# A change to a kernel

A Trainium2 kernel in raw Bass. Each change is traced through the code before it is run; then its result is given, and at the end why.

## The inputs

From the reference program:

~~~python
kernel_name = 'mk_xattn_ffn_d1_seqx_r8_60aa10'
~~~

The reference program's inputs, by name, type and shape:

~~~text
x: float32 [32, 64, 256]
ctx_2048: float32 [32, 64, 256]
mask_BxS2_ik0: int32 [32, 64]
L0_xattn_Wq: float32 [256, 256]
L0_xattn_bq: float32 [256]
L0_xattn_Wk: float32 [256, 256]
L0_xattn_bk: float32 [256]
L0_xattn_Wv: float32 [256, 256]
L0_xattn_bv: float32 [256]
L0_xattn_Wo: float32 [256, 256]
L0_xattn_bo: float32 [256]
L0_xattn_ln_gamma: float32 [256]
L0_xattn_ln_beta: float32 [256]
L0_xattn_residual_scale: float32 []
L0_ffn_gate_w: float32 [8, 256]
L0_ffn_wd: float32 [8, 64, 256]
L0_ffn_bd: float32 [8, 64]
L0_ffn_wu: float32 [8, 256, 64]
L0_ffn_bu: float32 [8, 256]
L0_ffn_ws_d: float32 [64, 256]
L0_ffn_bs_d: float32 [64]
L0_ffn_ws_u: float32 [256, 64]
L0_ffn_bs_u: float32 [256]
~~~

## The kernel

This version passes the check below. Parts that the changes do not touch are left out, as marked.

~~~python
import numpy as np
import concourse.bass as bass
from concourse import mybir
from contextlib import ExitStack
B, S, H = 32, 64, 256
NH, HD = 16, 16
NE, BOT = 8, 64
TOK = B * S
P = 128
KT = H // P
CH = 256
NCH = TOK // CH
TPC = CH // P
BPC = CH // S
PAIRS = NH // 2
# ... lines 16 to 21 stand in the diff
E_HI = float(np.exp(50.0))
E_LO = float(np.exp(-50.0))
# ... lines 24 to 31 stand in the diff
    with es:
        def sb(name, shape, dt=f32):
            return es.enter_context(nc.sbuf_tensor(name, shape, dt))
# ... lines 35 to 53 stand in the diff
        rs_in, rs, rs2 = sb("rs_in", [P, 1]), sb("rs", [P, 1]), sb("rs2", [P, 1])
        x_sb = sb("x_sb", [P, NCH * TPC * H])
        y_sb = sb("y_sb", [P, NCH * TPC * H])
        ctx_sb = sb("ctx_sb", [P, KT, CH])
# ... lines 58 to 61 left out
        ht_sb = sb("ht_sb", [P, KT, CH])
        qt_sb, kt_sb = sb("qt_sb", [P, KT, CH]), sb("kt_sb", [P, KT, CH])
        qbd = sb("qbd", [P, 2, KT, 2, PPH, CH])
        vbd = sb("vbd", [P, BPC, PAIRS, 2, HD])
# ... lines 66 to 72 left out
        mean_o, coef_d = sb("mean_o", [P, NCH * TPC]), sb("coef_d", [P, NCH * TPC])
        st2, mv2 = sb("st2", [P, TPC, 6]), sb("mv2", [P, TPC, 2])
# ... lines 75 to 103 stand in the diff
        p_nm1, p_nm2, mvo_free = sem("p_nm1"), sem("p_nm2"), sem("mvo_free")
# ... lines 105 to 110 stand in the diff
                                                    sem("ctxn_ready"), sem("o_psum"))
        t_ready, statso_raw, statso = sem("t_ready"), sem("statso_raw"), sem("statso")
        p_veo, p_pwo, xb_ready, coef_o = sem("p_veo"), sem("p_pwo"), sem("xb_ready"), sem("coef_o")
        u_ready, y_ready, stats2_raw, stats2 = (sem("u_ready"), sem("y_ready"), sem("stats2_raw"),
                                                sem("stats2"))
        p_ve2, p_pw2, coef2 = sem("p_ve2"), sem("p_pw2"), sem("coef2")
        h2_ready, t2_psum, h2t_ready = sem("h2_ready"), sem("t2_psum"), sem("h2t_ready")
        sg_psum, lg_ready, lt_psum, lt_ready = (sem("sg_psum"), sem("lg_ready"), sem("lt_psum"),
                                                sem("lt_ready"))
        m8_ready, i8_ready, dl_ready, e2_ready, eq_ready = (sem("m8_ready"), sem("i8_ready"),
                                                            sem("dl_ready"), sem("e2_ready"),
                                                            sem("eq_ready"))
        s12_ready, r1_ready, r2_ready, w_ready, comb_ready = (sem("s12_ready"), sem("r1_ready"),
# ... lines 124 to 129 stand in the diff
            return buf[:, bass.ds((c * TPC + t) * H, H)]
        def chunk(buf, c):
            return buf[:, bass.ds(c * TPC * H, TPC * H)]
        def held(engine, value):
            return value if isinstance(value, int) else engine.snap(engine.to_reg(value))
        def wait_alone(engine, signal, value, passed):
            engine.wait_ge(passed, 1)
            engine.wait_ge(signal, value)
        block = es.enter_context(nc.Block())
        @block.sync
        def _(sp):
            def load_ctx(c):
                src = ctx_t[0] if isinstance(c, int) and c == 0 else ctx_t[bass.ds(c, 1)]
                if not (isinstance(c, int) and c == 0):
# ... lines 144 to 150 stand in the diff
                        nc.sync.dma_start(qbd[r:r + HD, slot, :, par, j, :],
                                          qt_sb[r:r + HD, :, :]).then_inc(qbd_in, 16)
# ... lines 153 to 175 stand in the diff
            prepare(NCH - 1, 1)
            with nc.sync.Fori(0, NCH) as j:
                sp.wait_ge(out_ready, j + 1)
                nc.sync.dma_start(out[bass.ds(j * CH, CH), :].rearrange("(t p) d -> p t d", p=P),
                                  chunk(y_sb, j).rearrange("p (t d) -> p t d", d=H)).then_inc(stored, 16)
            sp.wait_ge(stored, 16 * NCH)
        @block.tensor
# ... lines 183 to 197 stand in the diff
                    for k in range(KT):
# ... lines 199 to 211 stand in the diff
                    for par in range(2):
# ... lines 213 to 228 left out
            def project_out(c):
                pe.wait_ge(ctxn_ready, c + 1)
                for t in range(TPC):
                    for k in range(KT):
                        done = matmul(b_o[:, t * H:(t + 1) * H], ctxn[:, k, t * P:(t + 1) * P],
# ... lines 234 to 246 stand in the diff
                    transpose_h(c + 1)
                scores(1, slot)
                if nxt:
                    queries(c + 1)
# ... lines 251 to 263 stand in the diff
                    values(c + 1)
# ... lines 265 to 269 left out
            def transpose_h2(c):
                pe.wait_ge(h2_ready, c + 1)
                for k in range(KT):
# ... lines 273 to 284 stand in the diff
                for t in range(TPC):
                    done = nc.tensor.transpose(b_gt[:, CH + t * NE:CH + (t + 1) * NE],
                                               lg_sb[BOT:SG, t * P:(t + 1) * P], ident[BOT:SG, BOT:SG])
                done.then_inc(lt_psum, 1)
# ... lines 289 to 363 stand in the diff
                act.wait_ge(coef1, c + 1)
                for t in range(TPC):
                    done = nc.scalar.activation(h_sb[:, t, :], tile(x_sb, c, t), ACT.Identity,
                                                bias=nmr1[:, t:t + 1], scale=rstd1[:, t:t + 1])
                done.then_inc(h_ready, 1)
            def take_ht(c):
                act.wait_ge(t_psum, c + 1)
# ... lines 371 to 392 stand in the diff
                nc.scalar.activation(e_sb[:, b % 2, :], b_s[b % 2][:, :], ACT.Exp,
                                     scale=SCORE_SCALE).then_inc(e_ready, 1)
            def attend(c, nxt, after):
                exp(c, 0)
                if nxt:
                    take_ht(c + 1)
                exp(c, 1)
                if nxt:
# ... lines 401 to 410 stand in the diff
                    done = nc.scalar.activation(h2_sb[:, t, :], tile(y_sb, c, t), ACT.Identity,
# ... lines 412 to 425 stand in the diff
                    m = 2 * half + q
# ... lines 427 to 468 stand in the diff
            def stats_x(c, n, before):
# ... lines 470 to 483 left out
            def divide(c):
                dve.wait_ge(den_psum, c + 1)
                V.reciprocal(rden[:, :], b_den[:, :]).then_inc(rden_ready, 1)
# ... lines 487 to 498 stand in the diff
                done.then_inc(statso_raw, 1)
                wait_alone(dve, statso_raw, c + 1, stats1_raw)
                dve.wait_ge(mvo_free, c + 1)
# ... lines 502 to 508 stand in the diff
                    done = V.scalar_tensor_tensor(u_sb[:, t, :], tile(y_sb, c, t), mean_o[:, n],
# ... lines 510 to 512 left out
                for t in range(TPC):
                    n = bass.ds(c * TPC + t, 1)
# ... lines 515 to 545 stand in the diff
                              b_gt[:, CH:CH + TPC * NE]).then_inc(lt_ready, 1)
# ... lines 547 to 551 left out
                V.tensor_tensor(dl[:, :].unsqueeze(2), m8[:, :, 1:2], m8[:, :, 0:1],
                                ALU.subtract).then_inc(dl_ready, 1)
                for t in range(TPC):
                    done = V.max_index(i8[:, t, :], m8[:, t, :], lt_sb[:, t, :])
# ... lines 556 to 562 stand in the diff
                dve.wait_ge(e2_ready, c + 1)
                V.tensor_scalar(s12[:, :], e2[:, :], 1.0, None, ALU.add).then_inc(s12_ready, 1)
# ... lines 565 to 570 left out
                V.tensor_tensor(w0[:, :, :], eq0[:, :, :], r1[:, :].unsqueeze(2).broadcast_to([P, TPC, NE]),
                                ALU.mult)
# ... lines 573 to 611 stand in the diff
            dve.wait_ge(cap_set, 1)
            V.tensor_scalar(mask_f[:, :], mask_f[:, :], 0.5, E_HI, ALU.is_gt, ALU.mult).then_inc(cap_set, 1)
            dve.wait_ge(rs_set, 1)
            V.tensor_tensor(rs2[:, :], rs[:, :], rs[:, :], ALU.mult).then_inc(rs_set, 1)
# ... lines 616 to 642 stand in the diff
            def coef_x(c, n, first=False):
                wait_alone(pool, stats1, n, pool_const)
                G.tensor_scalar(ve1[:, :].unsqueeze(2), mv1[:, :, 1:2], LN_EPS, 1.0, ALU.add,
                                ALU.mult).then_inc(p_ve1, 1)
                wait_alone(pool, p_ve1, n, pool_const)
                G.tensor_scalar(nm1[:, :].unsqueeze(2), mv1[:, :, 0:1], -1.0, 0.0, ALU.mult,
                                ALU.add).then_inc(p_nm1, 1)
                pool.wait_ge(p_nm1, c + 1)
                if not first:
                    pool.wait_ge(h_ready, c)
                G.tensor_tensor(rstd1[:, :], ve1[:, :], neg_half[:, :], ALU.pow).then_inc(p_pw1, 1)
                pool.wait_ge(p_pw1, c + 1)
                G.tensor_tensor(nmr1[:, :], nm1[:, :], rstd1[:, :], ALU.mult).then_inc(coef1, 1)
# ... lines 656 to 686 left out
            def attend(c, prev, after):
                if after:
                    coef_x(c + 2, held(pool, c + 3))
                    pool.wait_ge(coef1, c + 3)
                if prev:
                    coef_delta(c - 1)
            def exp_difference(c):
                pool.wait_ge(dl_ready, c + 1)
                G.tensor_tensor(e2[:, :], base_e[:, :], dl[:, :], ALU.pow).then_inc(e2_ready, 1)
            for n, (dst, value) in enumerate(((neg_half, -0.5), (base_e, float(np.e)))):
                G.memset(dst[:, :], value).then_inc(pool_const, 1)
# ... lines 698 to 731 stand in the diff
    a = {k: np.asarray(v) for k, v in i.items()}
# ... lines 733 to 735 left out
    d["mask_t"] = a["mask_BxS2_ik0"].T
# ... lines 737 to 743 stand in the diff
    d["vecs"] = np.concatenate([a["L0_xattn_bq"].reshape(KT, P), a["L0_xattn_bk"].reshape(KT, P),
                                a["L0_xattn_bv"].reshape(KT, P),
                                a["L0_ffn_bd"].reshape(PM, P), np.concatenate([bs, bs])[None]]).T
# ... lines 747 to 761 stand in the diff
    from concourse.bass_utils import run_bass_kernel_spmd
# ... lines 763 to 773 left out
~~~

## The check

Each version is built for the chip and then run in the instruction-level simulator with its race detector on. The run must end, and the outputs must be finite and agree with the reference within bounds. A version can fail by a data race, a semaphore race, a deadlock, NaN or inf, wrong values, a read of memory that it has not written, or a refusal by the build. The simulator fills memory that was never written with NaN and refuses most reads of bytes that still belong to an earlier tile.

## Change 1, to the kernel above

~~~diff
--- before.py
+++ after.py
@@ -16,6 +16,8 @@
 PPH = PAIRS // KT
 PM = NE * BOT // P
 SG = BOT + NE
+NP = 3
+ONES = BOT + NP * NE
 LN_EPS = 1e-5
 SUM_EPS = 1e-8
 SCORE_SCALE = 1.0 / float(np.sqrt(HD))
@@ -24,8 +26,8 @@
 RES_MAX = 0.3
 C_BQ, C_BK, C_BV, C_BD, C_BS, C_N = 0, KT, 2 * KT, 3 * KT, 3 * KT + PM, 3 * KT + PM + 1
 def xattn_moe(nc, x, ctx_t, mask_t, wq, wk, wv, wo, bo, gamma, beta, rscale, vecs,
-              wdn, wsg, wup, wsu, bu, bsu, ident_d, sel_d, out):
-    f32 = mybir.dt.float32
+              wdn, wsg, wup, w5, ident_d, sel_d, out):
+    f32, bf16 = mybir.dt.float32, mybir.dt.bfloat16
     ALU = mybir.AluOpType
     ACT = mybir.ActivationFunctionType
     es = ExitStack()
@@ -35,19 +37,21 @@
         def sem(name):
             return es.enter_context(nc.semaphore(name))
         wq_sb, wk_sb, wo_sb = sb("wq_sb", [P, KT, H]), sb("wk_sb", [P, KT, H]), sb("wo_sb", [P, KT, H])
-        wv_sb = sb("wv_sb", [P, KT, 2, P])
+        wv_sb = sb("wv_sb", [P, KT, H])
         bo_sb, gamma_sb, beta_sb = sb("bo_sb", [P, H]), sb("gamma_sb", [P, H]), sb("beta_sb", [P, H])
         vec_sb = sb("vec_sb", [P, C_N])
         wdn_sb = sb("wdn_sb", [P, KT, NE * BOT])
         wsg_sb = sb("wsg_sb", [P, KT, SG])
         wup_sb = sb("wup_sb", [P, PM, H])
-        w5_sb = sb("w5_sb", [SG + 1, H])
-        ident = sb("ident", [P, P])
+        w5_sb = sb("w5_sb", [ONES + 1, H])
         wobv_sb = sb("wobv_sb", [P, H])
-        sel_sb = sb("sel_sb", [SG, PM, P])
+        sel_f, sel_sb = sb("sel_f", [NP * NE, PM, P]), sb("sel_sb", [NP * NE, PM, P], bf16)
+        ident_h = sb("ident_h", [P, P], bf16)
         ones_bd = sb("ones_bd", [P, 32])
         neg_half, base_e = sb("neg_half", [P, TPC]), sb("base_e", [P, TPC])
-        iota = sb("iota", [P, NE])
+        const_sb = sb("const_sb", [P, P + NE + P // HD])
+        ident, iota, head_of = const_sb[:, 0:P], const_sb[:, P:P + NE], const_sb[:, P + NE:]
+        bq_head = sb("bq_head", [P, KT, P // HD])
         mask_i = sb("mask_i", [P, B], mybir.dt.int32)
         mask_f = sb("mask_f", [P, B])
         e_cap = sb("e_cap", [P, B])
@@ -75,29 +79,33 @@
         ve2, nm2 = sb("ve2", [P, TPC]), sb("nm2", [P, TPC])
         rstd2, nmr2 = sb("rstd2", [P, NCH * TPC]), sb("nmr2", [P, NCH * TPC])
         h2_sb = sb("h2_sb", [P, TPC, H])
-        h2t_sb = sb("h2t_sb", [P, KT, CH])
+        h2t_sb = sb("h2t_sb", [P, 2, KT, CH])
         g_sb, gc_sb = sb("g_sb", [P, PM, CH]), sb("gc_sb", [P, PM, CH])
-        hs_sb = sb("hs_sb", [P, CH])
+        hs_sb = sb("hs_sb", [P, 2, CH])
         lg_sb = sb("lg_sb", [SG, CH])
         lt_sb, m8 = sb("lt_sb", [P, TPC, NE]), sb("m8", [P, TPC, NE])
         i8 = sb("i8", [P, TPC, NE], mybir.dt.uint32)
         eq0, eq1 = sb("eq0", [P, TPC, NE]), sb("eq1", [P, TPC, NE])
         w0, w1 = sb("w0", [P, TPC, NE]), sb("w1", [P, TPC, NE])
-        comb = sb("comb", [P, TPC, NE])
+        comb, rest = sb("comb", [P, TPC, NE]), sb("rest", [P, TPC, NE])
+        parts = sb("parts", [P, TPC, NP, NE], bf16)
+        cr_sb = sb("cr_sb", [NP * NE, CH], bf16)
         dl, e2 = sb("dl", [P, TPC]), sb("e2", [P, TPC])
         s12, r1, r2 = sb("s12", [P, TPC]), sb("r1", [P, TPC]), sb("r2", [P, TPC])
         banks = [es.enter_context(nc.psum_tensor(f"bank{n}", [P, 512], f32)) for n in range(8)]
         b_t, b_q, b_k, b_s, b_pv, b_den, b_o = (banks[0], banks[1], banks[2], banks[3:5], banks[5],
                                                 banks[6], banks[7])
+        b_q0 = (banks[6], banks[5])
         b_t2, b_sg, b_gt, b_d, b_bc, b_u = banks[0], banks[1], banks[2], banks[3:5], banks[5:7], banks[7]
+        b_ct = b_gt[0:NP * NE, 0:CH // 2].bitcast(bf16)
         x0_in, x1_in, xr_in = sem("x0_in"), sem("x1_in"), sem("xr_in")
         ident_in, wq_in, wk_in, wv_in, vec_in = (sem("ident_in"), sem("wq_in"), sem("wk_in"),
                                                  sem("wv_in"), sem("vec_in"))
-        mask_in, attn_w_in, ffn_w_in, iota_in = (sem("mask_in"), sem("attn_w_in"), sem("ffn_w_in"),
-                                                 sem("iota_in"))
+        mask_in, attn_w_in, ffn_w_in = sem("mask_in"), sem("attn_w_in"), sem("ffn_w_in")
+        bq_head_ready, q0_ready = sem("bq_head_ready"), sem("q0_ready")
         ctx_in, qbd_in, stored = sem("ctx_in"), sem("qbd_in"), sem("stored")
-        zeros_set, pool_const, ones_set, hs_ones, cap_set, rs_set = (
-            sem("zeros_set"), sem("pool_const"), sem("ones_set"), sem("hs_ones"), sem("cap_set"),
+        zeros_set, pool_const, ones_set, hs_ones, vbd_zeros, cap_set, rs_set = (
+            sem("zeros_set"), sem("pool_const"), sem("ones_set"), sem("hs_ones"), sem("vbd_zeros"), sem("cap_set"),
             sem("rs_set"))
         stats1_raw, stats1, p_ve1, p_pw1, coef1 = (sem("stats1_raw"), sem("stats1"), sem("p_ve1"),
                                                    sem("p_pw1"), sem("coef1"))
@@ -105,6 +113,7 @@
         bias_psum, bias_ready = sem("bias_psum"), sem("bias_ready")
         h_ready, t_psum, ht_ready = sem("h_ready"), sem("t_psum"), sem("ht_ready")
         q_psum, k_psum, v_psum = sem("q_psum"), sem("k_psum"), sem("v_psum")
+        q_psum0 = (sem("q_psum0_a"), sem("q_psum0_b"))
         qt_ready, kt_ready, vbd_ready = sem("qt_ready"), sem("kt_ready"), sem("vbd_ready")
         s_psum, e_ready, p_ready = sem("s_psum"), sem("e_ready"), sem("p_ready")
         den_psum, rden_ready, ctxn_ready, o_psum = (sem("den_psum"), sem("rden_ready"),
@@ -124,6 +133,7 @@
                                                               sem("r2_ready"), sem("w_ready"),
                                                               sem("comb_ready"))
         ct_psum, ct_ready, hs_ready = sem("ct_psum"), sem("ct_ready"), sem("hs_ready")
+        sel_ready, rest_ready = sem("sel_ready"), sem("rest_ready")
         d_psum, bc_psum, g_ready, gc_ready = sem("d_psum"), sem("bc_psum"), sem("g_ready"), sem("gc_ready")
         u_psum, out_ready = sem("u_psum"), sem("out_ready")
         def tile(buf, c, t):
@@ -144,7 +154,7 @@
                     src = src.rearrange("a p k t -> (a p) k t")
                 nc.sync.dma_start(ctx_sb[:, :, :], src).then_inc(ctx_in, 16)
             def spread_q(c, slot):
-                sp.wait_ge(qt_ready, c + 1)
+                sp.wait_ge(qt_ready, c)
                 for par in range(2):
                     for j in range(PPH):
                         r = HD * (2 * j + par)
@@ -153,23 +163,27 @@
             xv = x.rearrange("(n p) d -> p n d", p=P)
             xs = x_sb[:, :].rearrange("p (n d) -> p n d", d=H)
             nc.sync.dma_start(xs[:, 0:TPC], xv[:, 0:TPC]).then_inc(x0_in, 16)
-            nc.sync.dma_start(ident[:, :], ident_d[:, 0:P]).then_inc(ident_in, 16)
+            load_ctx(0)
+            nc.sync.dma_start(const_sb[:, :], ident_d).then_inc(ident_in, 16)
             nc.sync.dma_start(wq_sb[:, :, :], wq).then_inc(wq_in, 16)
-            load_ctx(0)
             nc.sync.dma_start(xs[:, TPC:2 * TPC], xv[:, TPC:2 * TPC]).then_inc(x1_in, 16)
-            sp.wait_ge(zeros_set, 1)
-            spread_q(0, 0)
-            nc.sync.dma_start(xs[:, 2 * TPC:], xv[:, 2 * TPC:]).then_inc(xr_in, 16)
-            nc.sync.dma_start(iota[:, :], ident_d[:, P:P + NE]).then_inc(iota_in, 16)
+            for dst, src in ((wo_sb[:, :, :], wo), (bo_sb[:, :], bo.partition_broadcast(P)),
+                             (gamma_sb[:, :], gamma.partition_broadcast(P)),
+                             (beta_sb[:, :], beta.partition_broadcast(P))):
+                nc.sync.dma_start(dst, src).then_inc(attn_w_in, 16)
+            for dst, src in ((mask_i[0:S, :], mask_t), (mask_i[S:P, :], mask_t),
+                             (rs_in[:, :], rscale.partition_broadcast(P))):
+                nc.sync.dma_start(dst, src).then_inc(mask_in, 16)
+            nc.sync.dma_start(xs[:, 2 * TPC:4 * TPC], xv[:, 2 * TPC:4 * TPC]).then_inc(xr_in, 16)
+            nc.sync.dma_start(xs[:, 4 * TPC:], xv[:, 4 * TPC:]).then_inc(xr_in, 16)
             for dst, src in ((wdn_sb[:, :, :], wdn), (wsg_sb[:, :, :], wsg), (wup_sb[:, :, :], wup),
-                             (w5_sb[0:BOT, :], wsu), (w5_sb[BOT:SG, :], bu), (w5_sb[SG:SG + 1, :], bsu),
-                             (sel_sb[BOT:SG, :, :], sel_d)):
+                             (w5_sb[:, :], w5), (sel_f[:, :, :], sel_d)):
                 nc.sync.dma_start(dst, src).then_inc(ffn_w_in, 16)
             def prepare(c, slot):
                 sp.wait_ge(v_psum, c)
                 load_ctx(c)
                 spread_q(c, slot)
-            sp.wait_ge(zeros_set, 2)
+            sp.wait_ge(zeros_set, 1)
             with nc.sync.Fori(1, NCH - 1, 2) as i:
                 prepare(i, 1)
                 prepare(i + 1, 0)
@@ -183,15 +197,13 @@
         def _(pe):
             def matmul(o, w, m, first=True, last=True):
                 return nc.tensor.matmul(o, w, m, start=first, stop=last)
-            def transpose_h(c, first=False):
-                if not first:
-                    pe.wait_ge(vbd_ready, c)
+            def transpose_h(c):
                 pe.wait_ge(h_ready, c + 1)
                 for k in range(KT):
                     for t in range(TPC):
                         o = k * CH + t * P
                         done = nc.tensor.transpose(b_t[:, o:o + P], h_sb[:, t, k * P:(k + 1) * P],
-                                                   ident[:, :])
+                                                   ident)
                 done.then_inc(t_psum, 1)
             def project(dst, w, m_sb, done_sem):
                 for m in range(KT):
@@ -199,13 +211,13 @@
                         done = matmul(dst[:, m * CH:(m + 1) * CH], w[:, k, m * P:(m + 1) * P],
                                       m_sb[:, k, :], k == 0, k == KT - 1)
                 done.then_inc(done_sem, 1)
-            def values(c):
-                for b in range(BPC):
+            def values(c, first=False):
+                if not first:
+                    pe.wait_ge(qt_ready, c)
+                for g in range(BPC // 2):
                     for k in range(KT):
-                        for par in range(2):
-                            done = matmul(b_t[S * par:S * par + S, b * P:(b + 1) * P],
-                                          ctx_sb[:, k, b * S:(b + 1) * S], wv_sb[:, k, par, :],
-                                          k == 0, k == KT - 1)
+                        done = matmul(b_q[:, g * H:(g + 1) * H], ctx_sb[:, k, g * P:(g + 1) * P],
+                                      wv_sb[:, k, :], k == 0, k == KT - 1)
                 done.then_inc(v_psum, 1)
             def scores(b, slot):
                 for hf in range(KT):
@@ -234,13 +246,24 @@
                                       wo_sb[:, k, :], k == 0, k == KT - 1)
                 done.then_inc(o_psum, 1)
             def queries(c):
+                pe.wait_ge(vbd_ready, c)
                 pe.wait_ge(ht_ready, c + 1)
                 project(b_q, wq_sb, ht_sb, q_psum)
+            def first_queries():
+                pe.wait_ge(ht_ready, 1)
+                for m in range(KT):
+                    for k in range(KT):
+                        done = matmul(b_q0[m][:, 0:CH], wq_sb[:, k, m * P:(m + 1) * P], ht_sb[:, k, :],
+                                      k == 0, k == KT - 1)
+                    done.then_inc(q_psum0[m], 1)
             def keys(c):
                 pe.wait_ge(ctx_in, 16 * (c + 1))
                 project(b_k, wk_sb, ctx_sb, k_psum)
             def attend(c, slot, prev, nxt):
-                pe.wait_ge(qbd_in, 16 * 2 * PPH * (c + 1))
+                if prev:
+                    pe.wait_ge(qbd_in, 16 * 2 * PPH * c)
+                else:
+                    pe.wait_ge(q0_ready, 2)
                 pe.wait_ge(kt_ready, c + 1)
                 scores(0, slot)
                 if nxt:
@@ -251,13 +274,19 @@
                 if prev:
                     project_out(c - 1)
                 pe.wait_ge(vbd_ready, c + 1)
+                if not nxt:
+                    transpose_h2(0)
                 weigh(c, 0)
                 scores(2, slot)
+                if not nxt:
+                    shared_and_gates(0, 0)
                 weigh(c, 1)
                 scores(3, slot)
                 if nxt:
                     keys(c + 1)
                 weigh(c, 2)
+                if not nxt:
+                    logits_to_tokens(0)
                 weigh(c, 3)
                 denominators(c)
                 if nxt:
@@ -273,12 +302,13 @@
                     for t in range(TPC):
                         o = k * CH + t * P
                         done = nc.tensor.transpose(b_t2[:, o:o + P], h2_sb[:, t, k * P:(k + 1) * P],
-                                                   ident[:, :])
+                                                   ident)
                 done.then_inc(t2_psum, 1)
-            def shared_and_gates(c):
+            def shared_and_gates(c, slot):
                 pe.wait_ge(h2t_ready, c + 1)
                 for k in range(KT):
-                    done = matmul(b_sg[0:SG, 0:CH], wsg_sb[:, k, :], h2t_sb[:, k, :], k == 0, k == KT - 1)
+                    done = matmul(b_sg[0:SG, 0:CH], wsg_sb[:, k, :], h2t_sb[:, slot, k, :], k == 0,
+                                  k == KT - 1)
                 done.then_inc(sg_psum, 1)
             def logits_to_tokens(c):
                 wait_alone(pe, lg_ready, c + 1, t_psum)
@@ -289,75 +319,80 @@
             def combine_to_rows(c):
                 pe.wait_ge(comb_ready, c + 1)
                 for t in range(TPC):
-                    done = nc.tensor.transpose(b_gt[0:NE, t * P:(t + 1) * P], comb[:, t, :], ident[:, :])
+                    done = nc.tensor.transpose(b_ct[:, t * P:(t + 1) * P],
+                                               parts[:, t, :, :].rearrange("p n e -> p (n e)"),
+                                               ident_h[:, :])
                 done.then_inc(ct_psum, 1)
-            def down(c, half):
+            def down(c, half, slot):
                 for q in range(2):
                     m = 2 * half + q
                     for k in range(KT):
                         done = matmul(b_d[half][:, q * CH:(q + 1) * CH], wdn_sb[:, k, m * P:(m + 1) * P],
-                                      h2t_sb[:, k, :], k == 0, k == KT - 1)
+                                      h2t_sb[:, slot, k, :], k == 0, k == KT - 1)
                 done.then_inc(d_psum, 1)
-            def broadcast_combine(c):
-                pe.wait_ge(ct_ready, c + 1)
+            def broadcast_combine():
                 for half in range(2):
                     for q in range(2):
-                        done = matmul(b_bc[half][:, q * CH:(q + 1) * CH], sel_sb[BOT:SG, 2 * half + q, :],
-                                      hs_sb[BOT:SG, :])
+                        done = matmul(b_bc[half][:, q * CH:(q + 1) * CH], sel_sb[:, 2 * half + q, :],
+                                      cr_sb[:, :])
                     done.then_inc(bc_psum, 1)
-            def up(c, t):
+            def up(c, t, slot):
                 tok = slice(t * P, (t + 1) * P)
-                matmul(b_u[:, t * H:(t + 1) * H], hs_sb[0:SG + 1, tok], w5_sb[:, :], True, False)
+                matmul(b_u[:, t * H:(t + 1) * H], hs_sb[0:ONES + 1, slot, tok], w5_sb[:, :], True, False)
                 for m in range(PM):
                     if t == 0 and m % 2 == 0:
                         pe.wait_ge(gc_ready, 2 * c + m // 2 + 1)
                     done = matmul(b_u[:, t * H:(t + 1) * H], gc_sb[:, m, tok], wup_sb[:, m, :],
                                   False, m == PM - 1)
                 return done
-            def mix(c, prev, nxt):
-                down(c, 0)
-                combine_to_rows(c)
+            def mix(c, slot, prev, nxt):
                 if nxt:
                     transpose_h2(c + 1)
-                down(c, 1)
-                broadcast_combine(c)
-                pe.wait_ge(hs_ready, c + 1)
-                if nxt:
-                    shared_and_gates(c + 1)
+                down(c, 0, slot)
+                if prev:
+                    combine_to_rows(c)
+                down(c, 1, slot)
+                if not prev:
+                    project_out(NCH - 1)
+                    combine_to_rows(c)
+                pe.wait_ge(ct_ready, c + 1)
+                broadcast_combine()
+                if nxt:
+                    pe.wait_ge(hs_ready, c + 1)
+                    shared_and_gates(c + 1, 1 - slot)
                 if prev:
                     pe.wait_ge(out_ready, c)
-                up(c, 0)
+                else:
+                    pe.wait_ge(t_ready, NCH)
+                up(c, 0, slot)
                 if nxt:
                     logits_to_tokens(c + 1)
-                up(c, 1).then_inc(u_psum, 1)
-            pe.wait_ge(ident_in, 16)
-            transpose_h(0, True)
-            pe.wait_ge(wq_in, 16)
-            queries(0)
+                up(c, 1, slot).then_inc(u_psum, 1)
             pe.wait_ge(wk_in, 16)
             keys(0)
-            pe.wait_ge(wv_in, 16)
-            values(0)
+            pe.wait_ge(ident_in, 16)
+            transpose_h(0)
+            pe.wait_ge(wq_in, 16)
+            first_queries()
             pe.wait_ge(ones_set, 2)
-            attend(0, 0, False, True)
             pe.wait_ge(vec_in, 16)
             pe.wait_ge(attn_w_in, 16 * 4)
             bias_through_wo()
+            pe.wait_ge(wv_in, 16)
+            values(0, True)
+            attend(0, 0, False, True)
             pe.wait_ge(bias_ready, 1)
             with nc.tensor.Fori(1, NCH - 1, 2) as i:
                 attend(i, 1, True, True)
                 attend(i + 1, 0, True, True)
+            pe.wait_ge(ffn_w_in, 16 * 5)
+            pe.wait_ge(sel_ready, 1)
             attend(NCH - 1, 1, True, False)
-            pe.wait_ge(ffn_w_in, 16 * 7)
-            transpose_h2(0)
-            shared_and_gates(0)
-            logits_to_tokens(0)
-            project_out(NCH - 1)
-            pe.wait_ge(t_ready, NCH)
-            mix(0, False, True)
-            with nc.tensor.Fori(1, NCH - 1) as j:
-                mix(j, True, True)
-            mix(NCH - 1, True, False)
+            mix(0, 0, False, True)
+            with nc.tensor.Fori(1, NCH - 1, 2) as j:
+                mix(j, 1, True, True)
+                mix(j + 1, 0, True, True)
+            mix(NCH - 1, 1, True, False)
         @block.scalar
         def _(act):
             def normalise(c):
@@ -371,22 +406,25 @@
                 nc.scalar.activation(ht_sb[:, :, :].rearrange("p k t -> p (k t)"), b_t[:, :],
                                      ACT.Copy).then_inc(ht_ready, 1)
             def take_q(c):
-                act.wait_ge(q_psum, c + 1)
+                act.wait_ge(q_psum, c)
                 for m in range(KT):
                     done = nc.scalar.activation(qt_sb[:, m, :], b_q[:, m * CH:(m + 1) * CH], ACT.Identity,
                                                 bias=vec_sb[:, C_BQ + m:C_BQ + m + 1])
                 done.then_inc(qt_ready, 1)
-            def take_kv(c):
+            def take_k(c):
                 act.wait_ge(k_psum, c + 1)
                 for m in range(KT):
                     done = nc.scalar.activation(kt_sb[:, m, :], b_k[:, m * CH:(m + 1) * CH], ACT.Identity,
                                                 bias=vec_sb[:, C_BK + m:C_BK + m + 1])
                 done.then_inc(kt_ready, 1)
+            def take_v(c):
                 act.wait_ge(v_psum, c + 1)
-                for par in range(2):
-                    r = slice(S * par, S * par + S)
-                    done = nc.scalar.activation(vbd[r, :, :, par, :].rearrange("p b q d -> p (b q) d"),
-                                                b_t[r, :].rearrange("p (b d) -> p b d", d=HD), ACT.Copy)
+                for n in range(2):
+                    for par in range(2):
+                        for g in range(BPC // 2):
+                            src = b_q[S * n:S * n + S, g * H + par * P:g * H + par * P + P]
+                            done = nc.scalar.activation(vbd[S * par:S * par + S, 2 * g + n, :, par, :],
+                                                        src.rearrange("p (q d) -> p q d", d=HD), ACT.Copy)
                 done.then_inc(vbd_ready, 1)
             def exp(c, b):
                 act.wait_ge(s_psum, BPC * c + b + 1)
@@ -401,10 +439,19 @@
                     take_q(c + 1)
                 if after:
                     normalise(c + 2)
+                elif nxt:
+                    normalise2(0)
+                else:
+                    take_h2t(0, 0)
                 exp(c, 2)
+                if not nxt:
+                    take_logits(0)
                 exp(c, 3)
-                if nxt:
-                    take_kv(c + 1)
+                if not nxt:
+                    normalise2(1)
+                if nxt:
+                    take_k(c + 1)
+                    take_v(c + 1)
             def normalise2(c):
                 act.wait_ge(coef2, c + 1)
                 for t in range(TPC):
@@ -412,14 +459,21 @@
                                                 bias=nmr2[:, bass.ds(c * TPC + t, 1)],
                                                 scale=rstd2[:, bass.ds(c * TPC + t, 1)])
                 done.then_inc(h2_ready, 1)
-            def take_h2t(c):
+            def take_h2t(c, slot):
                 act.wait_ge(t2_psum, c + 1)
-                nc.scalar.activation(h2t_sb[:, :, :].rearrange("p k t -> p (k t)"), b_t2[:, :],
+                nc.scalar.activation(h2t_sb[:, slot, :, :].rearrange("p k t -> p (k t)"), b_t2[:, :],
                                      ACT.Copy).then_inc(h2t_ready, 1)
-            def gelu_shared(c):
+            def gelu_shared(c, slot):
                 act.wait_ge(sg_psum, c + 1)
-                nc.scalar.activation(hs_sb[0:BOT, :], b_sg[0:BOT, 0:CH], ACT.Gelu,
+                nc.scalar.activation(hs_sb[0:BOT, slot, :], b_sg[0:BOT, 0:CH], ACT.Gelu,
                                      bias=vec_sb[0:BOT, C_BS:C_BS + 1]).then_inc(hs_ready, 1)
+            def take_logits(c):
+                act.wait_ge(sg_psum, c + 1)
+                nc.scalar.activation(lg_sb[BOT:SG, :], b_sg[BOT:SG, 0:CH], ACT.Copy).then_inc(lg_ready, 1)
+            def take_combine(c, slot):
+                act.wait_ge(ct_psum, c + 1)
+                nc.scalar.activation(cr_sb[:, :], b_ct, ACT.Copy)
+                nc.scalar.activation(hs_sb[BOT:ONES, slot, :], b_ct, ACT.Copy).then_inc(ct_ready, 1)
             def gelu(c, half):
                 act.wait_ge(d_psum, 2 * c + half + 1)
                 for q in range(2):
@@ -427,42 +481,49 @@
                     done = nc.scalar.activation(g_sb[:, m, :], b_d[half][:, q * CH:(q + 1) * CH], ACT.Gelu,
                                                 bias=vec_sb[:, C_BD + m:C_BD + m + 1])
                 done.then_inc(g_ready, 1)
-            def mix(c, nxt):
-                if nxt:
-                    normalise2(c + 1)
+            def mix(c, slot, prev, nxt, after):
+                if nxt:
+                    take_h2t(c + 1, 1 - slot)
                 gelu(c, 0)
+                if prev:
+                    take_combine(c, slot)
                 gelu(c, 1)
-                if nxt:
-                    take_h2t(c + 1)
-                    act.wait_ge(u_psum, c + 1)
-                    gelu_shared(c + 1)
+                if not prev:
+                    take_combine(c, slot)
+                if nxt:
+                    take_logits(c + 1)
+                    gelu_shared(c + 1, 1 - slot)
+                if after:
+                    normalise2(c + 2)
+            nc.scalar.dma_start(wk_sb[:, :, :], wk).then_inc(wk_in, 16)
             nc.scalar.dma_start(vec_sb[:, :], vecs).then_inc(vec_in, 16)
-            nc.scalar.dma_start(wk_sb[:, :, :], wk).then_inc(wk_in, 16)
-            nc.scalar.dma_start(wv_sb[:, :, :, :], wv).then_inc(wv_in, 16)
-            nc.scalar.dma_start(mask_i[0:S, :], mask_t).then_inc(mask_in, 16)
-            nc.scalar.dma_start(mask_i[S:P, :], mask_t).then_inc(mask_in, 16)
-            nc.scalar.dma_start(rs_in[:, :], rscale.partition_broadcast(P)).then_inc(mask_in, 16)
-            nc.scalar.dma_start(wo_sb[:, :, :], wo).then_inc(attn_w_in, 16)
-            nc.scalar.dma_start(bo_sb[:, :], bo.partition_broadcast(P)).then_inc(attn_w_in, 16)
-            nc.scalar.dma_start(gamma_sb[:, :], gamma.partition_broadcast(P)).then_inc(attn_w_in, 16)
-            nc.scalar.dma_start(beta_sb[:, :], beta.partition_broadcast(P)).then_inc(attn_w_in, 16)
+            nc.scalar.dma_start(wv_sb[:, :, :], wv).then_inc(wv_in, 16)
             normalise(0)
+            act.wait_ge(vec_in, 16)
+            take_k(0)
             take_ht(0)
             normalise(1)
-            act.wait_ge(vec_in, 16)
-            take_q(0)
-            act.wait_ge(hs_ones, 1)
-            take_kv(0)
+            act.wait_ge(bq_head_ready, 1)
+            act.wait_ge(q_psum0[0], 1)
+            for g in range(P // HD):
+                done = nc.scalar.activation(qbd[:, 0, 0, g % 2, g // 2, :], b_q0[0][:, 0:CH], ACT.Identity,
+                                            bias=bq_head[:, 0, g:g + 1], scale=head_of[:, g:g + 1])
+            done.then_inc(q0_ready, 1)
+            act.wait_ge(vbd_zeros, 1)
+            take_v(0)
             with nc.scalar.Fori(0, NCH - 2) as i:
                 attend(i, True, True)
             attend(NCH - 2, True, False)
             attend(NCH - 1, False, False)
-            normalise2(0)
-            take_h2t(0)
-            gelu_shared(0)
-            with nc.scalar.Fori(0, NCH - 1) as j:
-                mix(j, True)
-            mix(NCH - 1, False)
+            act.wait_ge(hs_ones, 1)
+            gelu_shared(0, 0)
+            mix(0, 0, False, True, True)
+            with nc.scalar.Fori(1, NCH - 3, 2) as j:
+                mix(j, 1, True, True, True)
+                mix(j + 1, 0, True, True, True)
+            mix(NCH - 3, 1, True, True, True)
+            mix(NCH - 2, 0, True, True, False)
+            mix(NCH - 1, 1, True, False, False)
         @block.vector
         def _(dve):
             V = nc.vector
@@ -487,12 +548,13 @@
                 dve.wait_ge(rden_ready, c + 1)
                 V.tensor_tensor(ctxn[:, :, :].rearrange("p k t -> p (k t)"), b_pv[:, :], rden[:, :],
                                 ALU.mult).then_inc(ctxn_ready, 1)
-            def delta_stats(c):
+            def take_delta(c):
                 dve.wait_ge(o_psum, c + 1)
                 V.tensor_tensor(chunk(y_sb, c).rearrange("p (t d) -> p t d", d=H),
                                 b_o[:, :].rearrange("p (t d) -> p t d", d=H),
                                 wobv_sb[:, :].unsqueeze(1).broadcast_to([P, TPC, H]),
                                 ALU.add).then_inc(t_ready, 1)
+            def delta_stats(c):
                 wait_alone(dve, t_ready, c + 1, stats1_raw)
                 for t in range(TPC):
                     done = V.bn_stats(sto[:, t, :], tile(y_sb, c, t))
@@ -502,7 +564,7 @@
                 for t in range(TPC):
                     done = V.bn_aggr(mvo[:, t, :], sto[:, t, :])
                 done.then_inc(statso, 1)
-            def add_delta(c, first=False):
+            def add_delta(c):
                 dve.wait_ge(coef_o, c + 1)
                 for t in range(TPC):
                     n = bass.ds(c * TPC + t, 1)
@@ -515,31 +577,35 @@
                     done = V.scalar_tensor_tensor(tile(y_sb, c, t), u_sb[:, t, :], coef_d[:, n],
                                                   tile(x_sb, c, t), ALU.mult, ALU.add)
                 done.then_inc(y_ready, 1)
+            def y_stats(c):
                 wait_alone(dve, y_ready, held(dve, c + 1), stats1_raw)
                 for t in range(TPC):
                     done = V.bn_stats(st2[:, t, :], tile(y_sb, c, t))
                 done.then_inc(stats2_raw, 1)
                 wait_alone(dve, stats2_raw, c + 1, stats1_raw)
-                if not first:
+                if not (isinstance(c, int) and c == 0):
                     dve.wait_ge(p_nm2, c)
                 for t in range(TPC):
                     done = V.bn_aggr(mv2[:, t, :], st2[:, t, :])
                 done.then_inc(stats2, 1)
-            def attend(c, prev, after):
+            def attend(c, prev, after, last=False):
                 if after:
                     n, before = held(dve, c + 3), held(dve, c + 2)
                 cap(c, 0)
                 cap(c, 1)
                 if after:
                     stats_x(c + 2, n, before)
+                if isinstance(c, int) and c >= NCH - 3:
+                    add_delta(c - (NCH - 3))
+                    y_stats(c - (NCH - 3))
                 if prev:
+                    take_delta(c - 1)
                     delta_stats(c - 1)
                 cap(c, 2)
                 cap(c, 3)
+                if last:
+                    choose(0)
                 divide(c)
-            def take_logits(c):
-                dve.wait_ge(sg_psum, c + 1)
-                V.tensor_copy(lg_sb[BOT:SG, :], b_sg[BOT:SG, 0:CH]).then_inc(lg_ready, 1)
             def choose(c):
                 dve.wait_ge(lt_psum, c + 1)
                 V.tensor_copy(lt_sb[:, :, :].rearrange("p t e -> p (t e)"),
@@ -556,7 +622,7 @@
                 done.then_inc(i8_ready, 1)
                 dve.wait_ge(i8_ready, c + 1)
                 for n, eq in enumerate((eq0, eq1)):
-                    done = V.tensor_tensor(eq[:, :, :], iota[:, :].unsqueeze(1).broadcast_to([P, TPC, NE]),
+                    done = V.tensor_tensor(eq[:, :, :], iota.unsqueeze(1).broadcast_to([P, TPC, NE]),
                                            i8[:, :, n:n + 1].broadcast_to([P, TPC, NE]), ALU.is_equal)
                 done.then_inc(eq_ready, 1)
             def combine(c):
@@ -573,39 +639,59 @@
                 V.tensor_tensor(w1[:, :, :], eq1[:, :, :], r2[:, :].unsqueeze(2).broadcast_to([P, TPC, NE]),
                                 ALU.mult).then_inc(w_ready, 1)
                 dve.wait_ge(w_ready, c + 1)
-                V.tensor_tensor(comb[:, :, :], w0[:, :, :], w1[:, :, :], ALU.add).then_inc(comb_ready, 1)
-            def mix(c, nxt, after):
-                dve.wait_ge(ct_psum, c + 1)
-                V.tensor_copy(hs_sb[BOT:SG, :], b_gt[0:NE, 0:CH]).then_inc(ct_ready, 1)
-                for half in range(2):
-                    dve.wait_ge(bc_psum, 2 * c + half + 1)
-                    dve.wait_ge(g_ready, 2 * c + half + 1)
-                    V.tensor_tensor(gc_sb[:, 2 * half:2 * half + 2, :].rearrange("p m t -> p (m t)"),
-                                    g_sb[:, 2 * half:2 * half + 2, :].rearrange("p m t -> p (m t)"),
-                                    b_bc[half][:, :], ALU.mult).then_inc(gc_ready, 1)
-                if nxt:
-                    take_logits(c + 1)
-                    choose(c + 1)
-                if after:
-                    add_delta(c + 2)
+                V.tensor_tensor(comb[:, :, :], w0[:, :, :], w1[:, :, :], ALU.add)
+                V.tensor_tensor(parts[:, :, 0, :], w0[:, :, :], w1[:, :, :], ALU.add).then_inc(rest_ready, 1)
+                dve.wait_ge(rest_ready, 3 * c + 1)
+                V.tensor_tensor(rest[:, :, :], comb[:, :, :], parts[:, :, 0, :],
+                                ALU.subtract).then_inc(rest_ready, 1)
+                dve.wait_ge(rest_ready, 3 * c + 2)
+                V.tensor_copy(parts[:, :, 1, :], rest[:, :, :]).then_inc(rest_ready, 1)
+                dve.wait_ge(rest_ready, 3 * c + 3)
+                V.tensor_tensor(parts[:, :, 2, :], rest[:, :, :], parts[:, :, 1, :],
+                                ALU.subtract).then_inc(comb_ready, 1)
+            def write(c):
                 dve.wait_ge(u_psum, c + 1)
                 V.tensor_tensor(chunk(y_sb, c), b_u[:, :], chunk(y_sb, c), ALU.add).then_inc(out_ready, 1)
-                if nxt:
-                    combine(c + 1)
+            def weigh_experts(c, half):
+                dve.wait_ge(bc_psum, 2 * c + half + 1)
+                dve.wait_ge(g_ready, 2 * c + half + 1)
+                V.tensor_tensor(gc_sb[:, 2 * half:2 * half + 2, :].rearrange("p m t -> p (m t)"),
+                                g_sb[:, 2 * half:2 * half + 2, :].rearrange("p m t -> p (m t)"),
+                                b_bc[half][:, :], ALU.mult).then_inc(gc_ready, 1)
+            def mix(c, nxt, after):
+                combine(c)
+                write(c - 1)
+                if after:
+                    add_delta(c + 3)
+                weigh_experts(c, 0)
+                weigh_experts(c, 1)
+                if after:
+                    y_stats(c + 3)
+                if nxt:
+                    choose(c + 1)
             dve.wait_ge(x0_in, 16)
             stats_x(0, 1, None)
-            V.memset(qbd[:, 0, :, :, :, :], 0.0).then_inc(zeros_set, 1)
+            dve.wait_ge(ident_in, 16)
+            dve.wait_ge(vec_in, 16)
+            for hf in range(KT):
+                done = V.tensor_scalar(bq_head[:, hf, :], head_of, vec_sb[:, C_BQ + hf:C_BQ + hf + 1], None,
+                                       ALU.mult)
+            done.then_inc(bq_head_ready, 1)
             dve.wait_ge(stats1, 1)
             dve.wait_ge(x1_in, 16)
             stats_x(1, 2, 1)
-            V.memset(qbd[:, 1, :, :, :, :], 0.0).then_inc(zeros_set, 1)
-            V.memset(vbd[:, :, :, :, :], 0.0)
             V.memset(ones_bd[:, :], 0.0).then_inc(ones_set, 1)
             dve.wait_ge(ones_set, 1)
             for par in range(2):
                 done = V.memset(ones_bd[S * par:S * par + S, HD * par:HD * par + HD], 1.0 + SUM_EPS)
             done.then_inc(ones_set, 1)
-            V.memset(hs_sb[BOT:P, :], 1.0).then_inc(hs_ones, 1)
+            V.memset(hs_sb[BOT:P, :, :], 1.0).then_inc(hs_ones, 1)
+            dve.wait_ge(bq_head_ready, 1)
+            dve.wait_ge(q_psum0[1], 1)
+            for g in range(P // HD):
+                done = V.tensor_scalar(qbd[:, 0, 1, g % 2, g // 2, :], b_q0[1][:, 0:CH],
+                                       head_of[:, g:g + 1], bq_head[:, 1, g:g + 1], ALU.mult, ALU.add)
+            done.then_inc(q0_ready, 1)
             dve.wait_ge(mask_in, 16 * 3)
             V.tensor_copy(mask_f[:, :], mask_i[:, :]).then_inc(cap_set, 1)
             V.tensor_scalar(rs[:, :], rs_in[:, :], 0.0, RES_MAX, ALU.max, ALU.min).then_inc(rs_set, 1)
@@ -616,27 +702,37 @@
             dve.wait_ge(cap_set, 2)
             V.tensor_scalar(e_cap[:, :], mask_f[:, :], E_LO, None, ALU.max).then_inc(cap_set, 1)
             dve.wait_ge(cap_set, 3)
-            dve.wait_ge(xr_in, 16)
-            attend(0, False, True)
             dve.wait_ge(attn_w_in, 16 * 4)
             dve.wait_ge(bias_psum, 1)
             V.tensor_tensor(wobv_sb[:, :], b_o[:, 0:H], bo_sb[:, :], ALU.add).then_inc(bias_ready, 1)
+            dve.wait_ge(xr_in, 16)
+            attend(0, False, True)
+            dve.wait_ge(xr_in, 16 * 2)
             dve.wait_ge(bias_ready, 1)
-            with nc.vector.Fori(1, NCH - 2) as i:
+            dve.wait_ge(ffn_w_in, 16 * 5)
+            V.tensor_copy(sel_sb[:, :, :].rearrange("p m r -> p (m r)"),
+                          sel_f[:, :, :].rearrange("p m r -> p (m r)"))
+            V.tensor_copy(ident_h[:, :], ident).then_inc(sel_ready, 1)
+            with nc.vector.Fori(1, NCH - 3) as i:
                 attend(i, True, True)
+            attend(NCH - 3, True, True)
             attend(NCH - 2, True, False)
-            add_delta(0, True)
-            attend(NCH - 1, True, False)
-            add_delta(1)
-            take_logits(0)
+            attend(NCH - 1, True, False, True)
+            combine(0)
+            take_delta(NCH - 1)
+            weigh_experts(0, 0)
+            weigh_experts(0, 1)
             delta_stats(NCH - 1)
-            dve.wait_ge(iota_in, 16)
-            choose(0)
-            combine(0)
-            with nc.vector.Fori(0, NCH - 2) as j:
+            add_delta(3)
+            y_stats(3)
+            choose(1)
+            with nc.vector.Fori(1, NCH - 4, 2) as j:
                 mix(j, True, True)
+                mix(j + 1, True, True)
+            mix(NCH - 3, True, False)
             mix(NCH - 2, True, False)
             mix(NCH - 1, False, False)
+            write(NCH - 1)
         @block.gpsimd
         def _(pool):
             G = nc.gpsimd
@@ -698,34 +794,46 @@
                 pool.wait_ge(pool_const, n + 1)
             G.memset(mean_o[:, :], 0.0).then_inc(mvo_free, 1)
             pool.wait_ge(mvo_free, 1)
+            G.memset(vbd[:, :, :, :, :], 0.0).then_inc(vbd_zeros, 1)
+            pool.wait_ge(vbd_zeros, 1)
             coef_x(0, 1, True)
             pool.wait_ge(coef1, 1)
             coef_x(1, 2)
             pool.wait_ge(coef1, 2)
+            G.memset(qbd[:, 1, :, :, :, :], 0.0).then_inc(zeros_set, 1)
+            pool.wait_ge(zeros_set, 1)
             attend(0, False, True)
-            pool.wait_ge(xr_in, 16)
+            pool.wait_ge(xr_in, 16 * 2)
             pool.wait_ge(attn_w_in, 16 * 4)
             pool.wait_ge(rs_set, 2)
-            with nc.gpsimd.Fori(1, NCH - 2) as i:
+            with nc.gpsimd.Fori(1, NCH - 3) as i:
                 attend(i, True, True)
-            attend(NCH - 2, True, False)
-            pool.wait_ge(stats2, 1)
-            coef_y(0, 1)
-            attend(NCH - 1, True, False)
-            pool.wait_ge(stats2, 2)
-            coef_y(1, 2)
-            coef_delta(NCH - 1)
+            for c in range(3):
+                if c == 0:
+                    coef_x(NCH - 1, NCH)
+                    pool.wait_ge(coef1, NCH)
+                pool.wait_ge(stats2, c + 1)
+                coef_y(c, c + 1)
+                attend(NCH - 3 + c, True, False)
             exp_difference(0)
             pool.wait_ge(e2_ready, 1)
-            with nc.gpsimd.Fori(0, NCH - 2) as j:
-                n, before = held(pool, j + 3), held(pool, j + 2)
+            coef_delta(NCH - 1)
+            pool.wait_ge(stats2, 4)
+            coef_y(3, 4)
+            exp_difference(1)
+            pool.wait_ge(e2_ready, 2)
+            with nc.gpsimd.Fori(1, NCH - 3) as j:
+                n = held(pool, j + 4)
+                wait_alone(pool, stats2, n, pool_const)
+                coef_y(j + 3, n)
                 exp_difference(j + 1)
+                before = held(pool, j + 2)
                 wait_alone(pool, e2_ready, before, pool_const)
-                pool.wait_ge(stats2, n)
-                coef_y(j + 2, n)
-            exp_difference(NCH - 1)
+            for c in range(NCH - 2, NCH):
+                exp_difference(c)
+                pool.wait_ge(e2_ready, c + 1)
 _ORDER = ["x", "ctx_t", "mask_t", "wq", "wk", "wv", "wo", "bo", "gamma", "beta", "rscale", "vecs",
-          "wdn", "wsg", "wup", "wsu", "bu", "bsu", "ident_d", "sel_d"]
+          "wdn", "wsg", "wup", "w5", "ident_d", "sel_d"]
 def _layout(i):
     def rows(w, n):
         return w.T.reshape(-1, P, n).transpose(1, 0, 2)
@@ -737,7 +845,7 @@
     for n in "qko":
         d["w" + n] = rows(a["L0_xattn_W" + n], H)
     wv = rows(a["L0_xattn_Wv"], H).reshape(P, KT, PAIRS, 2, HD)
-    d["wv"] = wv.transpose(0, 1, 3, 2, 4).reshape(P, KT, 2, P)
+    d["wv"] = wv.transpose(0, 1, 3, 2, 4).reshape(P, KT, H)
     d["bo"], d["gamma"], d["beta"] = a["L0_xattn_bo"], a["L0_xattn_ln_gamma"], a["L0_xattn_ln_beta"]
     d["rscale"] = a["L0_xattn_residual_scale"].reshape(1)
     bs = a["L0_ffn_bs_d"]
@@ -747,15 +855,14 @@
     d["wdn"] = rows(a["L0_ffn_wd"].reshape(NE * BOT, H), NE * BOT)
     d["wsg"] = rows(np.concatenate([a["L0_ffn_ws_d"], a["L0_ffn_gate_w"]]), SG)
     d["wup"] = a["L0_ffn_wu"].transpose(0, 2, 1).reshape(PM, P, H).transpose(1, 0, 2)
-    d["wsu"] = a["L0_ffn_ws_u"].T
-    d["bu"] = a["L0_ffn_bu"]
-    d["bsu"] = a["L0_ffn_bs_u"].reshape(1, H)
+    d["w5"] = np.concatenate([a["L0_ffn_ws_u"].T] + [a["L0_ffn_bu"]] * NP + [a["L0_ffn_bs_u"].reshape(1, H)])
     d["ident_d"] = np.concatenate([np.eye(P, dtype=np.float32),
-                                   np.tile(np.arange(NE, dtype=np.float32), (P, 1))], axis=1)
+                                   np.tile(np.arange(NE, dtype=np.float32), (P, 1)),
+                                   np.repeat(np.eye(P // HD, dtype=np.float32), HD, axis=0)], axis=1)
     sel = np.zeros((NE, PM, P), np.float32)
     for e in range(NE):
         sel[e, e // 2, BOT * (e % 2):BOT * (e % 2) + BOT] = 1.0
-    d["sel_d"] = sel
+    d["sel_d"] = np.concatenate([sel] * NP)
     return {k: np.ascontiguousarray(v) for k, v in d.items()}
 def kernel(**inputs):
     import concourse.bacc as bacc
~~~

### Trace

1. Inventory of the diff, in order (NCH = 8, TPC = 2, KT = 2, CH = 256, SG = 72).
 - Constants: NP = 3, ONES = 88. Arguments: `w5` replaces three tensors; bf16 is added.
 - Buffers: `wv_sb` [P,2,256], `w5_sb` [89,256], `sel_f`/`sel_sb` [24,4,128], `ident_h`, `const_sb` [P,144], `bq_head`, two-slot `h2t_sb` and `hs_sb`, `rest`, `parts`, `cr_sb`.
 - PSUM: `b_q0` = banks 6 and 5; `b_ct` = bank 2, 24 rows, viewed as bf16.
 - Semaphores: `bq_head_ready`, `q0_ready`, `vbd_zeros`, `q_psum0`, `sel_ready`, `rest_ready`; `iota_in` goes.
 - Sync: loads reordered, chunk 0 of `qbd` no longer by DMA, `xr_in` now fed by two DMAs.
 - Tensor: values in bank 1, a first query projection, FFN work inside the last `attend`, new `mix` order.
 - Scalar: `take_k`/`take_v` split, logits and combine rows taken here, `u_psum` wait removed.
 - Vector: three-part bf16 split, `add_delta`/`y_stats` moved earlier, new startup and `mix`.
 - GpSimd: two memsets added, loops rescheduled.
 - Host layout: `wv`, `w5`, `ident_d`, `sel_d`.

2. DMA counts. `ffn_w_in` gets five DMAs and the waits ask 16 * 5. `attn_w_in` gets four against 16 * 4, `mask_in` three against 16 * 3. Each of these waits asks for the full total. `ident_in` has one DMA, and DVE waits for it before reading `head_of`, which also covers `iota`.

3. `xr_in`. Sync issues `xs[:, 2 * TPC:4 * TPC]` and, directly after it, `xs[:, 4 * TPC:]`, both `.then_inc(xr_in, 16)`, with no wait between. DVE then does `dve.wait_ge(xr_in, 16)` before `attend(0, False, True)`, and asks for `16 * 2` only after it. Must a count of 16 come from the first DMA? Each side has 128 partitions as its slowest dimension, so each DMA spreads over 16 engines, and each engine posts its own +1. The Trainium skill's DMA page states that two DMAs in flight sharing one semaphore can fill each other's count, so a wait for the first 16 can pass while part of the first has not landed. Ten increments from the first and six from the second meet this wait.

4. Does another line order the two? The second DMA is issued without waiting on DVE. Before `attend(0)`, DVE waits on `x0_in`, `x1_in`, `mask_in`, `attn_w_in` and `bias_psum`, among others. The attention and mask loads were issued before both x pieces, so their counts say nothing of the first x piece. `attend(0)` calls `stats_x(2, ...)`, whose purpose is the statistics of chunk 2, elements `4:6` of the first piece. Its body is left out, but ACT's `normalise(2)` also reads those tiles, through `coef1` alone. No printed line closes this.

5. First queries. `head_of` is `repeat(eye(8), 16)`, so column g selects rows 16g to 16g+15, matching r = HD * (2j + par). ACT fills hf 0 from bank 6 and DVE hf 1 from bank 5, with mask times q plus masked bias; the other rows become zero. PE waits `q0_ready` at 2, which needs both engines. That count cannot be met by one engine, and it also frees banks 5 and 6 before `weigh`.

6. Shifted query counts. `queries(1)` brings `q_psum` to 1, `take_q(1)` waits 1 and brings `qt_ready` to 1, and `spread_q(1, 1)` waits 1. PE `attend(1)` waits `qbd_in` at 128, eight DMAs. `spread_q(2, 0)` cannot add early: `qt_ready` at 2 needs `queries(2)`, which stands after PE's wait for 128. The slot-1 zeros come from GpSimd, with `sp.wait_ge(zeros_set, 1)` ahead of the first `prepare`.

7. Values in bank 1. `queries(c)` waits `vbd_ready` at c, so `take_v(c-1)` has read the bank; `values(c)` waits `qt_ready` at c, so `take_q(c)` has. Row block n of group g is batch 2g+n, and columns par * P onward hold that parity, which is what `take_v` copies. `transpose_h(c+1)` lost its `vbd_ready` wait, but bank 0 is now only read by `take_ht(c)`, and PE has waited for `ht_ready` at c+1.

8. The last `attend` as a possible cycle. ACT `take_h2t(0, 0)` needs `transpose_h2(0)`, standing before `weigh(7, 0)` and needing `h2_ready` 1 from ACT `attend(6)`. That needs `coef2` 1, then `stats2` 1, from DVE `attend(5)`, whose `coef_o` 1 came from GpSimd `attend(1)`. `take_logits(0)` follows `exp(7, 2)` and needs `shared_and_gates(0, 0)`, after `scores(2)`. `choose(0)` follows `cap(7, 3)`, and its transpose precedes `weigh(7, 3)`. The order has no cycle.

9. `mix` trips. PE runs 0, then j = 1, 3, 5 in pairs, then 7. ACT runs 0, 1 to 4, then 5, 6, 7. DVE runs chunk 0 inline, 1 to 4, 5, 6, 7, then `write(7)`. GpSimd's loop gives `coef_y` 4 to 7 and differences 2 to 5, then 6 and 7. At c = 1, DVE combines 1, writes 0 on `u_psum` 1, adds delta 4, weighs on `bc_psum` 3 and 4, then chooses 2. At c = 7 PE skips `hs_ready`, but `ct_ready` 8 comes from ACT after `gelu_shared(7, 1)` on the same FIFO.

10. Reuse after the removed `u_psum` wait. ACT `gelu_shared(c+1, 1-slot)` overwrites rows read by `up(c-1)`. ACT first waits for `t2_psum` c+2, whose transposes PE issues after `up(c-1)`, and PE page rules make matmuls complete in program order. `cr_sb` closes similarly through `ct_psum`; `gc_sb` through `write(c-1)` before `weigh_experts(c)`.

11. The bf16 path. `rest_ready` rises three per chunk, matching waits 3c+1 to 3c+3. Transposes have bf16 input, identity and output, with 128-element even runs, so each pair is an aligned word. K = 24 agrees for `sel_sb` and `cr_sb`; K = 89 agrees for `hs_sb[0:89]` and `w5`. Row 88 remains 1.0 from the memset. These operands look legal.

12. Weighing. The buffer rotations, bank handovers and counts close on printed lines. The open fault is the partial wait `dve.wait_ge(xr_in, 16)` with both DMAs outstanding, reached before the first attention chunk. Both increments are unordered on every schedule that issues them back to back, and the wait's ambiguity is what a semaphore check should report. A stale read of chunk 2 would be the consequence. The forecast is a semaphore race on `xr_in`; a pass would require the two loads to be treated as completing in order.

Verdict before the run: it fails with a semaphore race (chance of passing: 13 in 100).

### Result

The version failed with a semaphore race.

~~~text
SemaphoreRace: DVE (I-1129) waits for semaphore $102 xr_in >= 16, which can be met by SP (I-64) (incremented it to 16) and also by SP (I-65) (incremented it to 32): on hardware the wait may pass after either.
~~~

## Trying a fix

Step 3 found it: SP (I-64) and SP (I-65) are the two loads sharing `xr_in`, and DVE (I-1129) is `dve.wait_ge(xr_in, 16)`. A repair can give each load a separate count; a new semaphore keeps both in flight. No other printed wait has this slip.

~~~diff
--- before.py
+++ after.py
@@ -100,4 +100,5 @@
         b_ct = b_gt[0:NP * NE, 0:CH // 2].bitcast(bf16)
         x0_in, x1_in, xr_in = sem("x0_in"), sem("x1_in"), sem("xr_in")
+        xl_in = sem("xl_in")
         ident_in, wq_in, wk_in, wv_in, vec_in = (sem("ident_in"), sem("wq_in"), sem("wk_in"),
                                                  sem("wv_in"), sem("vec_in"))
@@ -176,5 +177,5 @@
                 nc.sync.dma_start(dst, src).then_inc(mask_in, 16)
             nc.sync.dma_start(xs[:, 2 * TPC:4 * TPC], xv[:, 2 * TPC:4 * TPC]).then_inc(xr_in, 16)
-            nc.sync.dma_start(xs[:, 4 * TPC:], xv[:, 4 * TPC:]).then_inc(xr_in, 16)
+            nc.sync.dma_start(xs[:, 4 * TPC:], xv[:, 4 * TPC:]).then_inc(xl_in, 16)
             for dst, src in ((wdn_sb[:, :, :], wdn), (wsg_sb[:, :, :], wsg), (wup_sb[:, :, :], wup),
                              (w5_sb[:, :], w5), (sel_f[:, :, :], sel_d)):
@@ -708,5 +709,5 @@
             dve.wait_ge(xr_in, 16)
             attend(0, False, True)
-            dve.wait_ge(xr_in, 16 * 2)
+            dve.wait_ge(xl_in, 16)
             dve.wait_ge(bias_ready, 1)
             dve.wait_ge(ffn_w_in, 16 * 5)
@@ -804,5 +805,6 @@
             pool.wait_ge(zeros_set, 1)
             attend(0, False, True)
-            pool.wait_ge(xr_in, 16 * 2)
+            pool.wait_ge(xr_in, 16)
+            pool.wait_ge(xl_in, 16)
             pool.wait_ge(attn_w_in, 16 * 4)
             pool.wait_ge(rs_set, 2)
~~~

Each semaphore now receives 16 from one load, so every wait asks for its full total. Chunks 2 and 3 rest on `xr_in`, chunks 4 to 7 on `xl_in`, which DVE awaits before its loop reaches `stats_x(4)`. Both GpSimd waits keep the old condition. One more semaphore fits the 256 on the core, of which some are reserved. The main risk is a second fault in the rescheduled `mix` or startup that the first report hid; the printed handovers look closed. Chance of passing: 73 in 100.

The patched version passed the check.

The run confirms that the shared `xr_in` count was the reported fault and that nothing else now fails the check; the patched version was not run on a chip. The patch cures the fault: each load has its own count, so each wait asks for a full total. It keeps the split and both loads in flight, at the price of one more semaphore. The two GpSimd waits together match the old condition.

## Why change 1 failed

The deciding rule stands in the message and in the Trainium skill's DMA page: two DMAs in flight that share a semaphore can fill each other's count, because each engine posts its own increment and completion is not FIFO per issuing engine. Before the change a single DMA, `xs[:, 2 * TPC:]`, fed the semaphore, so the same wait asked for the full total.

On a chip. A chip can be harmed. The wait can pass with part of tiles 4 to 7 not landed, and chunk 2's statistics and `normalise(2)` may read stale bytes (not run).

The trace in hindsight. The forecast was right, and by the real cause. Steps 3 and 4 decided it, and they hold: a wait for half the total with both loads outstanding, and no printed wait before `attend(0, False, True)` that covers the first piece.

Recounted: 128 on `qbd_in` is eight DMAs of 16, `rest_ready` rises three per chunk, ONES is 88 so K is 89, and the `mix` ranges on PE and ACT cover chunks 0 to 7, as DVE does with chunk 0 inline and `mix` for 1 to 7.

Step 4 rests partly on the left-out body of `stats_x` and says so; the message does not need it. The patched version changes only the semaphore of the second piece and the later waits for the two pieces, and passes, so the doubts closed in steps 5 to 11 show no fault in the simulator; it settles nothing about the chip.

To carry over. When two DMAs share a semaphore, as when one load is split in two, check each wait on it: if both can be in flight, only the full total of both proves that either has landed. An earlier partial wait is safe if the first DMA has a semaphore of its own, or if the second DMA is issued only after that wait or after the first has landed.
